# A change to a kernel

A Trainium2 kernel in raw Bass. Each change is traced through the code before it is run; then its result is given, and at the end why.

## The inputs

From the reference program:

~~~python
kernel_name = 'mk_macaron_d1_jaxref_r4_9d4e77'
~~~

The reference program's inputs, by name, type and shape:

~~~text
L0_attn_x: float32 [8, 512, 256]
L0_attn_weight: float32 [4096, 256]
L0_ffn_wqkv: float32 [2, 256, 1536]
L0_ffn_q_scale: float32 [2, 64]
L0_ffn_k_scale: float32 [2, 64]
L0_ffn_wo: float32 [2, 512, 256]
L0_ffn_ln_g: float32 [2, 256]
L0_ffn_ln_b: float32 [2, 256]
L0_ffn_w1: float32 [2, 256, 1364]
L0_ffn_b1: float32 [2, 1364]
L0_ffn_w2: float32 [2, 682, 256]
L0_ffn_b2: float32 [2, 256]
~~~

## The kernel

This version passes the check below. Parts that the changes do not touch are left out, as marked.

~~~python
from contextlib import ExitStack
import numpy as np
import concourse.bass as bass
from concourse import mybir
ALU = mybir.AluOpType
ACT = mybir.ActivationFunctionType
AX = mybir.AxisListType
F32 = mybir.dt.float32
F32R = mybir.dt.float32r
P = 128
B, N, D = 8, 512, 256
NT = N // P
KD = D // P
HEADS, DH = 8, 64
PAIRS = HEADS // 2
INNER = HEADS * DH
HID = int(D * 4 * 2 / 3)
FJ = HID // P
HR = HID - FJ * P
QK_SCALE = 8.0
EPS = 1e-5
LAYERS = 2
ROUNDS = LAYERS * B
GH = 16
GS = D // GH
# ... lines 26 to 32 left out
def rotary_tables():
    f = np.float32
    half = np.arange(0, DH, 2, dtype=f)
# ... lines 36 to 40 left out
    power = (t - f(N // 2)) / f(P // 2)
# ... lines 42 to 50 left out
def build(nc, ctx, x, g_w, wqkv, q_scale, k_scale, wo, ln_g, ln_b, w1, b1, w2, b2, tables, out):
    def sb(name, shape, dt=F32, c=ctx):
        return c.enter_context(nc.sbuf_tensor(name, shape, dt))
    def sem(name):
        return ctx.enter_context(nc.semaphore(name))
    def need(eng, s, value):
        if isinstance(value, int) and value <= 0:
            return
        eng.wait_ge(s, value)
    def need_apart(eng, *waits):
        for s, v in waits:
            need(eng, s, v)
            eng.sem_inc(S["apart"], 1)
    def f32(ap):
        return ap.bitcast(F32)
    stream = nc.dram_tensor("stream", (2 * ROUNDS, N, D), F32, kind="Internal").ap()
    x_mid = nc.dram_tensor("x_mid", (2, B, N, D), F32, kind="Internal").ap()
    def tokens(ap, row):
        if isinstance(row, int):
            return ap[row].rearrange("(t p) d -> p t d", p=P)
        return ap[bass.ds(row, 1)].rearrange("o (t p) d -> p (o t) d", p=P)
    ident = sb("ident", [P, P])
    mask = sb("mask", [P, 2 * P])
    minus_half = sb("minus_half", [P, 2 * HEADS])
# ... lines 75 to 78 left out
    wqkv_s = [sb(f"wqkv_{s}", [P, KD, 3 * INNER], F32R) for s in ("hi", "lo")]
    wo_s = [sb(f"wo_{s}", [P, PAIRS, D], F32R) for s in ("hi", "lo")]
    w1_s = [sb(f"w1_{s}", [P, KD, 2 * HID], F32R) for s in ("hi", "lo")]
    w2_s = [sb(f"w2_{s}", [P, FJ + 1, D], F32R) for s in ("hi", "lo")]
# ... lines 83 to 99 left out
    hT = [sb(f"hT_{s}", [P, KD, N], F32R, ffn_mem) for s in ("hi", "lo")]
    nT = [sb(f"nT_{s}", [P, KD, N], F32R, ffn_mem) for s in ("hi", "lo")]
    turned_qk = sb("turned_qk", [P, 2, 2, INNER], c=ffn_mem)
    m1 = [[turned_qk[:, w, r, :] for r in range(2)] for w in range(2)]
    qT = sb("qT", [P, PAIRS, N], c=ffn_mem)
    kT = sb("kT", [P, PAIRS, N], c=ffn_mem)
    v_s = [sb(f"v_{s}", [P, NT, PAIRS, 3 * DH], F32R, ffn_mem) for s in ("hi", "lo")]
    pT = [sb(f"pT_{s}", [P, 2, 7 * P], F32R, ffn_mem) for s in ("hi", "lo")]
    oT = [sb(f"oT_{s}", [P, 2, N], F32R, ffn_mem) for s in ("hi", "lo")]
    gate = sb("gate", [P, 2, N], c=ffn_mem)
    hid = sb("hid", [P, 2, N], c=ffn_mem)
    hid_r = sb("hid_r", [P, N], c=ffn_mem)
# ... lines 112 to 118 left out
    st = sb("st", [P, NT, 2, 6], c=ffn_mem)
    mv = sb("mv", [P, NT, 2], c=ffn_mem)
    ve = sb("ve", [P, NT], c=ffn_mem)
    rs = sb("rs", [P, NT], c=ffn_mem)
# ... lines 123 to 142 stand in the diff
    TB = [psum[:, 2, :], psum[:, 3, :]]
    AV = psum[:, 4, :]
    UB = psum[:, 5, :]
    ACC = [psum[:, 6, :], psum[:, 7, :]]
    names = """apart consts x0_in x0_stats x0_var x0_rs x0_z stage
        w_in0 w_in1 w_hi w_lo w_small rope_ok bias_mm bias_ok
        x_in x_stored shift_in xold_in
        pe_z pe_qkv pe_qk_t pe_s pe_p pe_av pe_wo pe_n pe_w1 pe_w2
        act_x act_z act_sq act_v act_qk act_exp act_p act_av act_n act_gate act_u
        dve_z dve_rope dve_sum dve_ssq dve_v dve_rq dve_add dve_red dve_s dve_nb dve_rz dve_p dve_av dve_wo
        dve_st dve_mv dve_var dve_n dve_nlo dve_hid dve_w2
        pool_r pool_q pool_m pool_k pool_n pool_rs pool_u
        g_in g_out g_st g_mv g_var g_rs g_y g_yhi g_ylo g_pack g_t g_tc g_s g_exp g_hi g_lo g_o g_ohi g_olo
        g_rz g_w g_acc g_st2 g_mv2 g_var2 g_rs2 g_z""".split()
    S = {n: sem(n) for n in names}
    def stage_end(eng, k):
        eng.drain().then_inc(S["stage"], 1)
        eng.wait_ge(S["stage"], 5 * (k + 1))
    block = ctx.enter_context(nc.Block())
    def rounds(eng, call, prep, a_round, w_a, w_f, last_f):
        n0 = call * ROUNDS
# ... lines 164 to 166 left out
        a_round(n0, f=None, final=False, nxt="first")
        a_round(n0 + 1, f=n0, final=False, nxt="loop0")
        with eng.Fori(n0 + 2, n0 + B) as n:
            a_round(n, f=n - 1, final=False, nxt="loop0")
        w_a(2 * call + 1)
        a_round(n0 + B, f=n0 + B - 1, final=False, nxt="loop1")
        w_f(2 * call + 1)
        with eng.Fori(n0 + B + 1, n0 + ROUNDS - 1) as n:
            a_round(n, f=n - 1, final=True, nxt="loop1")
        a_round(n0 + ROUNDS - 1, f=n0 + ROUNDS - 2, final=True, nxt=None)
        last_f(n0 + ROUNDS - 1)
# ... lines 178 to 182 left out
        return stage * (W_A + W_F) + (G_CHUNKS if stage >= 2 else 0)
    G_BASE = 2 * (W_A + W_F)
    CHUNK_DMAS = [1, 1, 1, 1, 1, 3] * 2 + [1] * G_CHUNKS + [1, 1, 1, 1, 1, 3] * 2
    def chunk_in(eng, k):
# ... lines 187 to 192 stand in the diff
            sp.dma_start(x_all[:, b * NT:(b + 1) * NT, :], tokens(x, b)).then_inc(S["x0_in"], 16)
        for b in range(B):
            sp.wait_ge(S["x0_z"], NT * (b + 1))
            sp.dma_start(tokens(stream, b), x_all[:, b * NT:(b + 1) * NT, :]).then_inc(S["x0_in"], 16)
        sp.wait_ge(S["x0_in"], 16 * 2 * B)
        stage_end(sp, 0)
        def chunk(k, dst_src):
            if k >= 2:
                sp.wait_ge(S["w_lo"], k - 1)
            for dst, src in dst_src:
                sp.dma_start(dst, src).then_inc(S[f"w_in{k % 2}"], 16)
        def w_a(stage):
            l, k = stage % LAYERS, w_base(stage)
            if stage:
                sp.wait_ge(S["pe_p"], 2 * HEADS * B * stage)
                sp.wait_ge(S["pe_s"], 2 * HEADS * B * stage)
            sp.dma_start(rope[:], tables).then_inc(S["w_small"], 16)
            for i, ap in enumerate((q_scale, k_scale)):
# ... lines 211 to 215 left out
        def w_f(stage):
            l, k = stage % LAYERS, w_base(stage) + W_A
            if stage % LAYERS:
                sp.wait_ge(S["pe_p"], 2 * HEADS * (B * stage + 1))
                sp.wait_ge(S["dve_w2"], 2 * B * stage)
# ... lines 221 to 223 left out
            for c in range(2):
                lo = HID * (1 - c)
# ... lines 226 to 235 left out
        def prep(n, stored):
# ... lines 237 to 239 left out
            need_apart(sp, *waits)
            sp.dma_start(xnext[:], tokens(stream, n)).then_inc(S["x_in"], 16)
        def f_part(m, final):
# ... lines 243 to 245 left out
            sp.dma_start(nrm[1:P, :, P:D], xmid[0:P - 1, :, P:D]).then_inc(S["shift_in"], 16)
            sp.dma_start(nrm[0:1, 1:NT, P:D], xmid[P - 1:P, 0:NT - 1, P:D]).then_inc(S["shift_in"], 16)
            return final
        def f_tail(m, final, call):
            if final:
                need_apart(sp, (S["pe_n"], KD * (m + 1)))
                before = x if call == 0 else x_mid[1]
                sp.dma_start(nrm[:], tokens(before, m - call * ROUNDS - B)).then_inc(S["xold_in"], 16)
            need_apart(sp, (S["dve_w2"], 2 * m + 2))
            if final:
                after = x_mid[0] if call == 0 else out
                sp.dma_start(tokens(after, m - call * ROUNDS - B), xmid[:]).then_inc(S["x_stored"], 16)
            else:
                sp.dma_start(tokens(stream, m + B), xmid[:]).then_inc(S["x_stored"], 16)
        for call in range(2):
            def a_round(n, f, final, nxt, call=call):
                if f is not None:
                    f_part(f, final)
                if nxt:
                    prep(n + 1, {"first": None, "loop0": 16 * (n - 1), "loop1": 16 * (n - 6)}[nxt])
                if f is not None:
# ... lines 267 to 270 left out
                sp.wait_ge(S["x_stored"], 16 * (m + 1))
                stage_end(sp, 1 + 2 * call)
            rounds(sp, call, prep, a_round, w_a, w_f, last_f)
            if call == 0:
# ... lines 275 to 287 stand in the diff
        nc.gpsimd.memset(ident[:], 0.0)
        nc.gpsimd.memset(mask[:], 0.0)
        nc.gpsimd.memset(half0[:], -0.5)
        nc.gpsimd.memset(minus_half[:], -0.5).then_inc(S["consts"], 1)
        pool.wait_ge(S["consts"], 1)
        nc.gpsimd.affine_select(out=ident[:], in_=ident[:], compare_op=ALU.not_equal, fill=1.0, base=0,
# ... lines 294 to 300 left out
        nc.gpsimd.tensor_tensor(rs0[:], ve0[:], half0[:], ALU.pow).then_inc(S["x0_rs"], 1)
# ... lines 302 to 308 left out
        def phase1(n, m):
            for step in PHASE1:
                kind, i = step[0], int(step[1])
                if kind == "k" and n is not None:
                    r = i % 2
                    pool.wait_ge(S["dve_rope"], 2 * (NT * n + i) + 1)
                    nc.gpsimd.tensor_tensor(m1[0][r], m1[0][r], m2[0][r], ALU.add).then_inc(S["pool_q"], 1)
                    pool.wait_ge(S["dve_rope"], 2 * (NT * n + i) + 2)
                    nc.gpsimd.tensor_tensor(m1[1][r], m1[1][r], m2[1][r], ALU.add).then_inc(S["pool_m"], 1)
# ... lines 318 to 324 left out
                    nc.gpsimd.tensor_tensor(kv, kv, rinv[:, i, HEADS:2 * HEADS].unsqueeze(2).to_broadcast([P, HEADS, DH]),
                                            ALU.mult).then_inc(S["pool_k"], 1)
                if m is None:
                    continue
                if kind == "v" and i == 0:
                    pool.wait_ge(S["dve_var"], m + 1)
                    nc.gpsimd.tensor_tensor(rs[:], ve[:], minus_half[:, 0:NT], ALU.pow).then_inc(S["pool_rs"], 1)
                if kind == "u":
                    hr, s = (hid[:, i % 2, :], P) if i < FJ else (hid_r[0:HR + 1, :], HR + 1)
                    pool.wait_ge(S["act_u"], (FJ + 1) * m + i + 1)
                    nc.gpsimd.tensor_tensor(pT[1][0:s, i % 2, 0:N], hr, f32(pT[0][0:s, i % 2, 0:N]), ALU.subtract
                                            ).then_inc(S["pool_u"], 1)
        def a_round(n, f, final, nxt):
            phase1(n, f)
            for h in range(HEADS):
                need_apart(pool, (S["dve_rz"], HEADS * n + h + 1))
                for i in range(NT):
                    a = P if i == 0 else 0
                    last = nc.gpsimd.tensor_scalar(probs[:, h % 3, i, a:], probs[:, h % 3, i, a:], rz[:, h, i:i + 1],
                                                   1.0, ALU.mult, ALU.mult)
                last.then_inc(S["pool_n"], 1)
        for call in range(2):
            def last_f(m, call=call):
                phase1(None, m)
# ... lines 349 to 367 stand in the diff
        copy = nc.scalar.copy
        stage_end(act, 0)
        def split_hi(k, outs):
            chunk_in(act, k)
            for o, i, scale in outs:
                if scale is None:
                    last = copy(o, i)
# ... lines 375 to 377 left out
        def w_a(stage):
            k = w_base(stage)
            need(act, S["pe_qkv"], 12 * B * stage)
            need(act, S["pe_wo"], PAIRS * B * stage)
            for kt in range(KD):
                split_hi(k + kt, [(wqkv_s[0][:, kt, :], WBUF[(k + kt) % 2], None)])
            split_hi(k + 2, [(wo_s[0][:].rearrange("p k d -> p (k d)"), WBUF[(k + 2) % 2][:, 0:PAIRS * D], None)])
# ... lines 385 to 395 left out
        def prep(n, stored):
            need(act, S["pe_qkv"], 12 * n)
            for half in range(KD):
                act.wait_ge(S["pe_z"], KD * n + half + 1)
                if half == 0:
                    copy(hT[0][:, 0, :], TB[0]).then_inc(S["act_z"], 1)
                else:
                    copy(hT[0][:, 1, 1:N], TB[1][:, 0:N - 1]).then_inc(S["act_z"], 1)
        def phase1(n, m):
            tb = 0
            for step in PHASE1:
                kind, i = step[0], int(step[1])
                if n is not None:
                    if kind == "q" and i == 0:
                        act.wait_ge(S["x_in"], 16 * (n + 1))
                        need(act, S["dve_wo"], 2 * n)
                        copy(xin[:], xnext[:]).then_inc(S["act_x"], 1)
# ... lines 413 to 425 left out
                    if kind in "QK":
# ... lines 427 to 429 left out
                        copy((qT, kT)[w][:, :, i * P:(i + 1) * P],
                             TB[(2 * i + w) % 2].rearrange("p (a q) -> p a q", a=PAIRS)).then_inc(S["act_qk"], 1)
                if m is not None:
                    if kind == "n":
                        need(act, S["pe_w1"], 12 * m)
                        for half in range(KD):
                            act.wait_ge(S["pe_n"], KD * m + half + 1)
                            copy(nT[0][:, half, :], TB[half]).then_inc(S["act_n"], 1)
# ... lines 438 to 444 left out
                    if kind == "u":
# ... lines 446 to 451 left out
                        copy(pT[0][0:s, i % 2, 0:N], hr).then_inc(S["act_u"], 1)
        def a_round(n, f, final, nxt):
            phase1(n, f)
            for s in range(SLOTS):
                if 0 <= s - 2 < HEADS:
                    h = s - 2
                    for half in range(2):
# ... lines 459 to 464 left out
                        copy(pT[0][:, h % 2, half * 4 * P:half * 4 * P + w], TB[half][:, 0:w]).then_inc(S["act_p"], 1)
                if s in AV_OUT:
# ... lines 467 to 470 left out
                    copy(oT[0][:, p % 2, :], AV).then_inc(S["act_av"], 1)
# ... lines 472 to 483 left out
        for call in range(2):
# ... lines 485 to 487 left out
            rounds(act, call, prep, a_round, w_a, w_f, last_f)
            if call == 0:
                for c in range(G_CHUNKS):
                    k = G_BASE + c
# ... lines 492 to 527 stand in the diff
        V = nc.vector
        for b in range(B):
            dve.wait_ge(S["x0_in"], 16 * B)
            for t in range(b * NT, (b + 1) * NT):
                V.bn_stats(st0[:, t, :], x_all[:, t, :]).then_inc(S["x0_stats"], 1)
        dve.wait_ge(S["x0_stats"], B * NT)
        for t in range(B * NT):
            V.bn_aggr(mv0[:, t, :], st0[:, t, :]).then_inc(S["x0_stats"], 1)
        dve.wait_ge(S["x0_stats"], 2 * B * NT)
        V.tensor_scalar(ve0[:], mv0[:, :, 1], EPS, None, ALU.add).then_inc(S["x0_var"], 1)
        dve.wait_ge(S["x0_rs"], 1)
        for t in range(B * NT):
            V.tensor_scalar(x_all[:, t, :], x_all[:, t, :], mv0[:, t, 0:1], rs0[:, t:t + 1], ALU.subtract, ALU.mult
                            ).then_inc(S["x0_z"], 1)
        stage_end(dve, 0)
        def split_lo(k, outs):
            dve.wait_ge(S["w_hi"], k + 1)
            for lo, hi, i, scale in outs:
# ... lines 546 to 590 left out
        def phase1(n, m, final):
            for step in PHASE1:
                kind, i = step[0], int(step[1])
                if n is not None:
                    if kind in "qk":
# ... lines 596 to 601 left out
                        src = RB[(3 * i + w) % 2]
# ... lines 603 to 610 left out
                    if kind == "v":
                        dve.wait_ge(S["act_v"], NT * n + i + 1)
                        v3 = [v[:, i].rearrange("p a (s d) -> p a s d", s=3)[:, :, ::2, :] for v in v_s]
                        V.tensor_tensor(v3[1], RB[(3 * i + 2) % 2].rearrange("p (a s d) -> p a s d", a=PAIRS, s=2),
                                        f32(v3[0]), ALU.subtract).then_inc(S["dve_v"], 1)
# ... lines 616 to 622 left out
                if m is not None:
                    if kind == "v" and i == 0:
                        need(dve, S["pe_n"], KD * m)
                        V.memset(nrm[0:1, 0, P:D], 0.0).then_inc(S["dve_st"], 1)
# ... lines 627 to 639 left out
                        V.tensor_scalar(ve[:], mv[:, :, 1], EPS, None, ALU.add).then_inc(S["dve_var"], 1)
# ... lines 641 to 653 left out
                    if kind == "a":
# ... lines 655 to 658 left out
                        V.scalar_tensor_tensor(hr, UB[0:s, :], b1t[0:s, 2 * i + 1:2 * i + 2], gate[0:s, i % 2, :],
                                               ALU.add, ALU.mult).then_inc(S["dve_hid"], 1)
                    if kind == "w" and i == FJ:
# ... lines 662 to 668 left out
                        if final:
                            dve.wait_ge(S["xold_in"], 16 * finals(m))
                            dve.wait_ge(S["dve_add"], 2 * finals(m))
                            for b in range(2):
                                xv = xmid[:, 2 * b:2 * b + 2, :].rearrange("p t d -> p (t d)")
                                V.scalar_tensor_tensor(xv, xv, 0.5, nrm[:, 2 * b:2 * b + 2, :].rearrange("p t d -> p (t d)"),
                                                       ALU.mult, ALU.add).then_inc(S["dve_w2"], 1)
        def a_round(n, f, final, nxt):
# ... lines 677 to 680 left out
            V.tensor_scalar(rq[:, 1], rinv[:, :, 0:HEADS], -QK_SCALE, None, ALU.mult).then_inc(S["dve_rq"], 1)
            for s in range(-1, SLOTS):
# ... lines 683 to 686 left out
                if 0 <= s - 2 < HEADS:
                    h = s - 2
                    for half in range(2):
                        dve.wait_ge(S["act_p"], 2 * (HEADS * n + h) + half + 1)
                        a, w = half * 4 * P, (4 - half) * P
                        V.tensor_tensor(pT[1][:, h % 2, a:a + w], TB[half][:, 0:w], f32(pT[0][:, h % 2, a:a + w]),
                                        ALU.subtract).then_inc(S["dve_p"], 1)
# ... lines 694 to 698 left out
                if s + 1 < HEADS:
                    h = s + 1
                    for half in range(2):
# ... lines 702 to 706 left out
                        need_apart(dve, *waits)
# ... lines 708 to 716 left out
                    V.tensor_tensor(nb[:, h, :], mx[:, h, :], rq[:, 1, :, h], ALU.mult).then_inc(S["dve_nb"], 1)
# ... lines 718 to 721 left out
            if f is not None:
                dve.wait_ge(S["x_stored"], 16 * n)
            for b in range(2):
                V.tensor_tensor(xmid[:, 2 * b:2 * b + 2, :].rearrange("p t d -> p (t d)"), ACC[b],
                                xin[:, 2 * b:2 * b + 2, :].rearrange("p t d -> p (t d)"), ALU.add
                                ).then_inc(S["dve_wo"], 1)
        for call in range(2):
            def finals(m, call=call):
                return m + 1 - B * (call + 1)
# ... lines 731 to 733 left out
            rounds(dve, call, prep, a_round, w_a, w_f, last_f)
            if call == 0:
                for c in range(G_CHUNKS):
                    k = G_BASE + c
# ... lines 738 to 809 stand in the diff
        mm, turn = nc.tensor.matmul, nc.tensor.transpose
        stage_end(pe, 0)
        def three(out_, lhs, rhs, start, stop, **kw):
            mm(out_, lhs[0], rhs[0], start=start, stop=False, **kw)
            mm(out_, lhs[1], rhs[0], start=False, stop=False, **kw)
            return mm(out_, lhs[0], rhs[1], start=False, stop=stop, **kw)
        def w_a(stage):
            weights_done(pe, w_base(stage) + W_A)
        def w_f(stage):
# ... lines 819 to 822 left out
            need(pe, S["dve_hid"], (FJ + 1) * B * stage)
            for j in range(FJ + 1):
                s = P if j < FJ else HR
                for c in range(2):
                    lo = HID * (1 - c) + j * P
# ... lines 828 to 841 left out
        def phase1(n, m):
            for step in PHASE1:
# ... lines 844 to 877 left out
                if m is not None:
# ... lines 879 to 885 left out
                    if kind in "ga":
# ... lines 887 to 894 left out
                        lo = HID * (1 - c) + i * P
# ... lines 896 to 910 left out
        def a_round(n, f, final, nxt):
            phase1(n, f)
            for s in range(-1, SLOTS):
# ... lines 914 to 950 left out
                if 0 <= s - 3 < HEADS:
# ... lines 952 to 958 left out
                    for j in range(NT):
                        w = 2 * P if j < NT - 1 else P
                        last = three(AV[:, j * P:j * P + w], [v[:, j, p, c:c + P] for v in v_s],
                                     [x_[:, h % 2, 2 * j * P:2 * j * P + w] for x_ in pT],
                                     h % 2 == 0 and j == 0, h % 2 == 1 and j == NT - 1, skip_group_check=True)
                    last.then_inc(S["pe_av"], 1)
                if s in AV_OUT:
                    p = AV_OUT.index(s)
                    pe.wait_ge(S["dve_av"], PAIRS * n + p + 1)
                    if p == 0 and f is not None:
                        pe.wait_ge(S["dve_w2"], 2 * (f + 1))
                    for t in range(NT):
                        last = three(ACC[t // 2][:, (t % 2) * D:(t % 2 + 1) * D],
                                     [o[:, p % 2, t * P:(t + 1) * P] for o in oT], [w_[:, p, :] for w_ in wo_s],
                                     p == 0 and t % 2 == 0, p == PAIRS - 1, skip_group_check=True)
                    last.then_inc(S["pe_wo"], 1)
        for call in range(2):
            def last_f(m, call=call):
                phase1(None, m)
                stage_end(pe, 1 + 2 * call)
# ... lines 979 to 1030 stand in the diff
def kernel(**inputs):
    import concourse.bacc as bacc
    from concourse.bass_utils import run_bass_kernel_spmd
    nc = bacc.Bacc("TRN2", target_bir_lowering=False, num_devices=1)
# ... lines 1035 to 1041 left out
    args.append(nc.dram_tensor("out", (B, N, D), F32, kind="ExternalOutput").ap())
# ... lines 1043 to 1045 left out
~~~

## The check

Each version is built for the chip and then run in the instruction-level simulator with its race detector on. The run must end, and the outputs must be finite and agree with the reference within bounds. A version can fail by a data race, a semaphore race, a deadlock, NaN or inf, wrong values, a read of memory that it has not written, or a refusal by the build. The simulator fills memory that was never written with NaN and refuses most reads of bytes that still belong to an earlier tile. The race detector takes semaphore waits and drains, with what follows from them, as order. Queue order serves between TensorE's matmuls and transposes, except in the row-tile case below; on another engine it does not order a compute instruction's write after an earlier compute instruction's read, whatever the distance. It also counts as data races, when nothing orders them, two engines on one PSUM bank and 32-partition quadrant, reads included; two matmuls from different row tiles of one tiling mode into one bank and quadrant; and two Pool instructions in which different Q7 cores both read or both write the same 16 partitions, the cores being counted from each operand's start partition. A wait on an engine's compute instruction covers its earlier compute instructions. Most reads of SBUF or PSUM bytes last written under another tensor's name are refused, padding included.

## Change 1, to the kernel above

~~~diff
--- before.py
+++ after.py
@@ -123,20 +123,24 @@
     ffn_mem.close()
     glb_mem = ExitStack()
     gw = [sb(f"gw_{s}", [P, GH * KD, D], F32R, glb_mem) for s in ("hi", "lo")]
-    gx = sb("gx", [P, NT, D], c=glb_mem)
-    gy = [sb(f"gy_{s}", [P, NT, D], F32R, glb_mem) for s in ("hi", "lo")]
+    gx = [sb(f"gx{r}", [P, NT, D], c=glb_mem) for r in range(2)]
+    flat_w1, flat_w2 = [[w_[:].rearrange("p k d -> p (k d)") for w_ in ws] for ws in (w1_s, w2_s)]
+    gy0 = [sb(f"gy_{s}", [P, NT, D], F32R, glb_mem)[:] for s in ("hi", "lo")]
+    gy = [gy0, [w_[:, 0:NT * D].rearrange("p (t d) -> p t d", d=D) for w_ in flat_w2]]
+    goT = [[w_[:, r * KD * N:(r + 1) * KD * N].rearrange("p (c n) -> p c n", n=N) for w_ in flat_w1]
+           for r in range(2)]
     ga = raw[:, 0:2 * NT * GH * GS].rearrange("p (s t h c g) -> p s t h c g", s=2, t=NT, h=GH // 4, c=4)
     gaT = sb("gaT", [P, 2, 2, N], F32R, glb_mem)
     ge = sb("ge", [P, 4, N], c=glb_mem)
     ges = [sb(f"ge_{s}", [P, 4, N], F32R, glb_mem) for s in ("hi", "lo")]
-    goT = [sb(f"goT_{s}", [P, KD, N], F32R, glb_mem) for s in ("hi", "lo")]
     gz = sb("gz", [P, GH, NT], c=glb_mem)
     grz = sb("grz", [P, GH, NT], c=glb_mem)
     gst = sb("gst", [P, NT, 6], c=glb_mem)
     gmv = sb("gmv", [P, NT, 2], c=glb_mem)
     gve = sb("gve", [P, NT], c=glb_mem)
     grs = sb("grs", [P, NT], c=glb_mem)
-    gn = ge[:, 0:2, :].rearrange("p a (b d) -> p (a b) d", d=D)
+    gn = sb("gn", [P, NT, D], c=glb_mem)
+    gout = sb("gout", [P, NT, D], c=glb_mem)
     glb_mem.close()
     psum = ctx.enter_context(nc.psum_tensor("psum", [P, 8, N], F32))
     RB = [psum[:, 0, :], psum[:, 1, :]]
@@ -187,6 +191,27 @@
         eng.wait_ge(S[f"w_in{k % 2}"], 16 * sum(CHUNK_DMAS[k % 2:k + 1:2]))
     def weights_done(eng, k):
         eng.wait_ge(S["w_lo"], k)
+    G_STEPS = GH * NT
+    def sequences(eng, body):
+        body(0, 0, "first")
+        with eng.Fori(0, B // 2 - 1) as pair:
+            body(2 * pair + 1, 1, "middle")
+            body(2 * pair + 2, 0, "middle")
+        body(B - 1, 1, "last")
+    def steps(which, tail):
+        return range(G_STEPS + (tail if which == "last" else 0))
+    def back(b, r, which, k, lag):
+        if k >= lag:
+            return (b, r, k - lag) if k - lag < G_STEPS else (None, None, None)
+        return (None, None, None) if which == "first" else (b - 1, 1 - r, k - lag + G_STEPS)
+    LAG_O = 2
+    LAG_W = LAG_O + NT
+    LAG_OUT = 5 - (NT - 1)
+    LAG_ADD = 11 - (NT - 1)
+    LAG_END = LAG_ADD + 1
+    TAIL = LAG_END + 4
+    NEXT_ST, NEXT_VAR, NEXT_POW, NEXT_N, NEXT_HI, NEXT_LO = 24, 26, 26, 28, 30, 32
+    END_ST, END_VAR, END_POW, END_N = LAG_END, LAG_END + 1, LAG_END + 1, LAG_END + 3
     @block.sync
     def _(sp):
         for b in range(B):
@@ -275,13 +300,22 @@
                 for c in range(G_CHUNKS):
                     chunk(G_BASE + c, [(WBUF[(G_BASE + c) % 2][:, 0:G_COLS * D].rearrange("p (k d) -> p k d", d=D),
                                         g_w[c * G_COLS * P:(c + 1) * G_COLS * P, :].rearrange("(k p) d -> p k d", p=P))])
-                with sp.Fori(0, B) as b:
-                    sp.dma_start(gx[:], tokens(x_mid[0], b)).then_inc(S["g_in"], 16)
+                for b in range(2):
+                    sp.dma_start(gx[b][:], tokens(x_mid[0], b)).then_inc(S["g_in"], 16)
+                def store(b, r):
                     need_apart(sp, (S["g_acc"], NT * GH * (b + 1)))
-                    sp.dma_start(tokens(x_mid[1], b), gx[:]).then_inc(S["g_out"], 16)
-                    need_apart(sp, (S["g_z"], NT * (b + 1)))
-                    sp.dma_start(tokens(stream, b + ROUNDS), gn[:]).then_inc(S["g_out"], 16)
-                    need_apart(sp, (S["g_out"], 32 * (b + 1)))
+                    sp.dma_start(tokens(x_mid[1], b), gx[r][:]).then_inc(S["g_out"], 16)
+                    need_apart(sp, (S["g_z"], b + 1))
+                    sp.dma_start(tokens(stream, b + ROUNDS), gout[:]).then_inc(S["g_out"], 16)
+                def sequence(b, r, which):
+                    if which != "first":
+                        store(b - 1, 1 - r)
+                        if which != "last":
+                            need_apart(sp, (S["g_out"], 32 * b))
+                            sp.dma_start(gx[1 - r][:], tokens(x_mid[0], b + 1)).then_inc(S["g_in"], 16)
+                sequences(sp, sequence)
+                store(B - 1, 1)
+                sp.wait_ge(S["g_out"], 32 * B)
                 stage_end(sp, 2)
     @block.gpsimd
     def _(pool):
@@ -349,19 +383,24 @@
                 stage_end(pool, 1 + 2 * call)
             rounds(pool, call, prep, a_round, w_a, w_f, last_f)
             if call == 0:
-                with pool.Fori(0, B) as b:
-                    pool.wait_ge(S["g_var"], b + 1)
-                    nc.gpsimd.tensor_tensor(grs[:], gve[:], minus_half[:, 0:NT], ALU.pow).then_inc(S["g_rs"], 1)
-                    for h in range(GH):
-                        for t in range(NT):
-                            k = h * NT + t
-                            pool.wait_ge(S["g_hi"], GH * NT * b + k + 1)
-                            if k >= 4:
-                                pool.wait_ge(S["g_o"], GH * NT * b + k - 3)
+                def power(s_in, s_out, b):
+                    pool.wait_ge(S[s_in], b + 1)
+                    nc.gpsimd.tensor_tensor(grs[:], gve[:], minus_half[:, 0:NT], ALU.pow).then_inc(S[s_out], 1)
+                def sequence(b, r, which):
+                    for k in steps(which, TAIL):
+                        if k < G_STEPS:
+                            pool.wait_ge(S["g_hi"], G_STEPS * b + k + 1)
+                            if which != "first" or k >= 4:
+                                pool.wait_ge(S["g_o"], KD * (G_STEPS * b + k - 3))
                             nc.gpsimd.tensor_tensor(ges[1][:, k % 4, :], ge[:, k % 4, :], f32(ges[0][:, k % 4, :]),
                                                     ALU.subtract).then_inc(S["g_lo"], 1)
-                    pool.wait_ge(S["g_var2"], b + 1)
-                    nc.gpsimd.tensor_tensor(grs[:], gve[:], minus_half[:, 0:NT], ALU.pow).then_inc(S["g_rs2"], 1)
+                        if k == NEXT_POW and which != "last":
+                            power("g_var", "g_rs", b + 1)
+                        c, _, kk = back(b, r, which, k, END_POW)
+                        if kk == G_STEPS - 1:
+                            power("g_var2", "g_rs2", c)
+                power("g_var", "g_rs", 0)
+                sequences(pool, sequence)
                 stage_end(pool, 2)
     @block.scalar
     def _(act):
@@ -492,36 +531,43 @@
                     split_hi(k, [(gw[0][:, c * G_COLS:(c + 1) * G_COLS, :].rearrange("p k d -> p (k d)"),
                                   WBUF[k % 2][:, 0:G_COLS * D], None)])
                 weights_done(act, G_BASE + G_CHUNKS)
-                with act.Fori(0, B) as b:
+                def y_hi(b, r):
                     act.wait_ge(S["g_y"], b + 1)
-                    copy(gy[0][:].rearrange("p t d -> p (t d)"), gn.rearrange("p t d -> p (t d)")).then_inc(S["g_yhi"], 1)
-                    def turned(pp):
-                        for side in range(2):
-                            act.wait_ge(S["g_t"], GH * b + 2 * pp + side + 1)
-                            if pp >= 2:
-                                act.wait_ge(S["g_s"], GH * NT * b + 8 * (pp - 1))
-                            copy(gaT[:, pp % 2, side, :], TB[side]).then_inc(S["g_tc"], 1)
-                    def out_hi(h):
-                        act.wait_ge(S["g_o"], NT * (GH * b + h) + NT)
-                        if h >= 1:
-                            act.wait_ge(S["g_w"], GH * b + h)
-                        for c in range(KD):
-                            copy(goT[0][:, c, :], psum[:, 4 + c, :]).then_inc(S["g_ohi"], 1)
-                    turned(0)
-                    for k in range(GH * NT + 2):
-                        if k % 8 == 2 and k // 8 + 1 < GH // 2:
-                            turned(k // 8 + 1)
-                        if k < GH * NT:
+                    need(act, S["g_o"], KD * G_STEPS * (b - 1))
+                    copy(gy[r][0].rearrange("p t d -> p (t d)"), gn[:].rearrange("p t d -> p (t d)")
+                         ).then_inc(S["g_yhi"], 1)
+                def turned(b, pp):
+                    for side in range(2):
+                        act.wait_ge(S["g_t"], GH * b + 2 * pp + side + 1)
+                        need(act, S["g_s"], G_STEPS * b + 8 * (pp - 1))
+                        copy(gaT[:, pp % 2, side, :], TB[side]).then_inc(S["g_tc"], 1)
+                def sequence(b, r, which):
+                    for k in steps(which, TAIL):
+                        if k % 8 == 2 and k < G_STEPS:
+                            pp = k // 8 + 1
+                            if pp < GH // 2:
+                                turned(b, pp)
+                            elif which != "last":
+                                turned(b + 1, 0)
+                        if k < G_STEPS:
                             h, t = k // NT, k % NT
-                            act.wait_ge(S["g_s"], GH * NT * b + k + 1)
-                            if k == 0:
-                                act.wait_ge(S["g_ylo"], b + 1)
-                            if k >= 4:
-                                act.wait_ge(S["g_lo"], GH * NT * b + k - 3)
+                            act.wait_ge(S["g_s"], G_STEPS * b + k + 1)
+                            if which != "first" or k >= 4:
+                                act.wait_ge(S["g_lo"], G_STEPS * b + k - 3)
                             nc.scalar.activation(ge[:, k % 4, :], RB[k % 2], ACT.Exp, scale=GSCALE,
                                                  accum_out=gz[:, h, t:t + 1]).then_inc(S["g_exp"], 1)
-                        if k >= 5 and (k - 5) % 4 == 0:
-                            out_hi((k - 5) // 4)
+                        c, _, kk = back(b, r, which, k, LAG_OUT)
+                        if kk is not None and kk % NT == NT - 1:
+                            h = kk // NT
+                            for half in range(KD):
+                                act.wait_ge(S["g_o"], KD * (NT * (GH * c + h) + NT - 1) + half + 1)
+                                need(act, S["g_w"], GH * c + h - 1)
+                                copy(goT[h % 2][0][:, half, :], psum[:, 4 + half, :]).then_inc(S["g_ohi"], 1)
+                        if k == NEXT_HI and which != "last":
+                            y_hi(b + 1, 1 - r)
+                y_hi(0, 0)
+                turned(0, 0)
+                sequences(act, sequence)
                 stage_end(act, 2)
     @block.vector
     def _(dve):
@@ -738,72 +784,95 @@
                     g2 = [g[:, c * G_COLS:(c + 1) * G_COLS, :].rearrange("p k d -> p (k d)") for g in gw]
                     split_lo(k, [(g2[1], g2[0], WBUF[k % 2][:, 0:G_COLS * D], None)])
                 dve.wait_ge(S["w_lo"], G_BASE + G_CHUNKS)
-                with dve.Fori(0, B) as b:
-                    def norm(src, sems, done):
-                        st_, mv_, var_, rs_ = sems
-                        for t in range(NT):
-                            last = V.bn_stats(gst[:, t, :], src[:, t, :])
-                        last.then_inc(S[st_], 1)
-                        need_apart(dve, (S[st_], b + 1))
-                        for t in range(NT):
-                            last = V.bn_aggr(gmv[:, t, :], gst[:, t, :])
-                        last.then_inc(S[mv_], 1)
-                        dve.wait_ge(S[mv_], b + 1)
-                        V.tensor_scalar(gve[:], gmv[:, :, 1], EPS, None, ALU.add).then_inc(S[var_], 1)
-                        dve.wait_ge(S[rs_], b + 1)
-                        for t in range(NT):
-                            last = V.tensor_scalar(gn[:, t, :], src[:, t, :], gmv[:, t, 0:1], grs[:, t:t + 1],
-                                                   ALU.subtract, ALU.mult)
-                            if done == "g_z":
-                                last.then_inc(S["g_z"], 1)
-                        if done != "g_z":
-                            last.then_inc(S[done], 1)
-                    dve.wait_ge(S["g_in"], 16 * (b + 1))
-                    norm(gx, ("g_st", "g_mv", "g_var", "g_rs"), "g_y")
+                def statistics(b, src, s_st, s_mv):
+                    for t in range(NT):
+                        last = V.bn_stats(gst[:, t, :], src[:, t, :])
+                    last.then_inc(S[s_st], 1)
+                    need_apart(dve, (S[s_st], b + 1))
+                    for t in range(NT):
+                        last = V.bn_aggr(gmv[:, t, :], gst[:, t, :])
+                    last.then_inc(S[s_mv], 1)
+                def variance(b, s_mv, s_var):
+                    dve.wait_ge(S[s_mv], b + 1)
+                    V.tensor_scalar(gve[:], gmv[:, :, 1], EPS, None, ALU.add).then_inc(S[s_var], 1)
+                def normalise(b, dst, src, s_rs, done):
+                    dve.wait_ge(S[s_rs], b + 1)
+                    for t in range(NT):
+                        last = V.tensor_scalar(dst[:, t, :], src[:, t, :], gmv[:, t, 0:1], grs[:, t:t + 1],
+                                               ALU.subtract, ALU.mult)
+                    last.then_inc(S[done], 1)
+                def y_lo(b, r):
                     dve.wait_ge(S["g_yhi"], b + 1)
-                    dve.wait_ge(S["g_y"], b + 1)
-                    V.tensor_tensor(gy[1][:].rearrange("p t d -> p (t d)"), gn.rearrange("p t d -> p (t d)"),
-                                    f32(gy[0][:].rearrange("p t d -> p (t d)")), ALU.subtract).then_inc(S["g_ylo"], 1)
+                    V.tensor_tensor(gy[r][1].rearrange("p t d -> p (t d)"), gn[:].rearrange("p t d -> p (t d)"),
+                                    f32(gy[r][0].rearrange("p t d -> p (t d)")), ALU.subtract).then_inc(S["g_ylo"], 1)
+                def pack(b, r, quarter):
                     dve.wait_ge(S["g_ylo"], b + 1)
-                    def add_head(h):
-                        dve.wait_ge(S["g_w"], GH * b + h + 1)
-                        dve.wait_ge(S["g_rz"], GH * b + h + 1)
-                        if h:
-                            dve.wait_ge(S["g_acc"], NT * (GH * b + h))
-                        for t in range(NT):
-                            V.scalar_tensor_tensor(gx[:, t, :], ACC[t // 2][:, (t % 2) * D:(t % 2 + 1) * D],
-                                                   grz[:, h, t:t + 1], gx[:, t, :], ALU.mult, ALU.add
-                                                   ).then_inc(S["g_acc"], 1)
-                    def pack(quarter):
-                        if quarter:
-                            dve.wait_ge(S["g_t"], GH * b + 4 * quarter)
-                        cols = slice(quarter * 4 * GS, (quarter + 1) * 4 * GS)
-                        for side, parts in enumerate(((0, 1, 0, 1), (0, 0, 1, 1))):
-                            for c, part in enumerate(parts):
-                                last = V.tensor_copy(ga[:, side, :, :, c, :],
-                                                     f32(gy[part][:, :, cols]).rearrange("p t (h g) -> p t h g", g=GS))
-                        last.then_inc(S["g_pack"], 1)
-                    pack(0)
-                    for k in range(GH * NT + 8):
-                        if k < GH * NT:
-                            dve.wait_ge(S["g_exp"], GH * NT * b + k + 1)
-                            if k >= 4:
-                                dve.wait_ge(S["g_o"], GH * NT * b + k - 3)
+                    need(dve, S["g_t"], GH * b + 4 * quarter)
+                    cols = slice(quarter * 4 * GS, (quarter + 1) * 4 * GS)
+                    for side, parts in enumerate(((0, 1, 0, 1), (0, 0, 1, 1))):
+                        for c, part in enumerate(parts):
+                            last = V.tensor_copy(ga[:, side, :, :, c, :],
+                                                 f32(gy[r][part][:, :, cols]).rearrange("p t (h g) -> p t h g", g=GS))
+                    last.then_inc(S["g_pack"], 1)
+                def sequence(b, r, which):
+                    for k in steps(which, TAIL):
+                        if k < G_STEPS:
+                            dve.wait_ge(S["g_exp"], G_STEPS * b + k + 1)
+                            if which != "first" or k >= 4:
+                                dve.wait_ge(S["g_o"], KD * (G_STEPS * b + k - 3))
                             V.tensor_copy(ges[0][:, k % 4, :], ge[:, k % 4, :]).then_inc(S["g_hi"], 1)
-                        if k % 16 == 4 and k // 16 < 3:
-                            pack(k // 16 + 1)
-                        if k >= 5 and (k - 5) % 4 == 0 and (k - 5) // 4 < GH:
-                            h = (k - 5) // 4
+                        if k % 16 == 4 and k < G_STEPS:
+                            quarter = k // 16 + 1
+                            if quarter < 4:
+                                pack(b, r, quarter)
+                            elif which != "last":
+                                pack(b + 1, 1 - r, 0)
+                        c, _, kk = back(b, r, which, k, LAG_OUT)
+                        if kk is not None and kk % NT == NT - 1:
+                            h = kk // NT
                             V.reciprocal(grz[:, h, :], gz[:, h, :]).then_inc(S["g_rz"], 1)
-                            for c in range(KD):
-                                dve.wait_ge(S["g_ohi"], KD * (GH * b + h) + c + 1)
-                                V.tensor_tensor(goT[1][:, c, :], psum[:, 4 + c, :], f32(goT[0][:, c, :]), ALU.subtract
-                                                ).then_inc(S["g_olo"], 1)
-                        if k >= 11 and (k - 11) % 4 == 0 and (k - 11) // 4 < GH:
-                            h = (k - 11) // 4
-                            add_head(h)
-                    dve.wait_ge(S["g_acc"], GH * NT * (b + 1))
-                    norm(gx, ("g_st2", "g_mv2", "g_var2", "g_rs2"), "g_z")
+                            for half in range(KD):
+                                dve.wait_ge(S["g_ohi"], KD * (GH * c + h) + half + 1)
+                                V.tensor_tensor(goT[h % 2][1][:, half, :], psum[:, 4 + half, :],
+                                                f32(goT[h % 2][0][:, half, :]), ALU.subtract).then_inc(S["g_olo"], 1)
+                        c, q, kk = back(b, r, which, k, LAG_ADD)
+                        if kk is not None and kk % NT == NT - 1:
+                            h = kk // NT
+                            dve.wait_ge(S["g_w"], GH * c + h + 1)
+                            dve.wait_ge(S["g_rz"], GH * c + h + 1)
+                            need(dve, S["g_acc"], NT * (GH * c + h))
+                            for t in range(NT):
+                                V.scalar_tensor_tensor(gx[q][:, t, :], ACC[t // 2][:, (t % 2) * D:(t % 2 + 1) * D],
+                                                       grz[:, h, t:t + 1], gx[q][:, t, :], ALU.mult, ALU.add
+                                                       ).then_inc(S["g_acc"], 1)
+                        c, q, kk = back(b, r, which, k, END_ST)
+                        if kk == G_STEPS - 1:
+                            dve.wait_ge(S["g_acc"], NT * GH * (c + 1))
+                            statistics(c, gx[q], "g_st2", "g_mv2")
+                        c, q, kk = back(b, r, which, k, END_VAR)
+                        if kk == G_STEPS - 1:
+                            variance(c, "g_mv2", "g_var2")
+                        c, q, kk = back(b, r, which, k, END_N)
+                        if kk == G_STEPS - 1:
+                            need(dve, S["g_out"], 32 * c)
+                            normalise(c, gout, gx[q], "g_rs2", "g_z")
+                        if which != "last":
+                            if k == NEXT_ST:
+                                dve.wait_ge(S["g_in"], 16 * (b + 2))
+                                statistics(b + 1, gx[1 - r], "g_st", "g_mv")
+                            if k == NEXT_VAR:
+                                variance(b + 1, "g_mv", "g_var")
+                            if k == NEXT_N:
+                                normalise(b + 1, gn, gx[1 - r], "g_rs", "g_y")
+                            if k == NEXT_LO:
+                                y_lo(b + 1, 1 - r)
+                dve.wait_ge(S["g_in"], 16 * 2)
+                statistics(0, gx[0], "g_st", "g_mv")
+                variance(0, "g_mv", "g_var")
+                normalise(0, gn, gx[0], "g_rs", "g_y")
+                y_lo(0, 0)
+                pack(0, 0, 0)
+                sequences(dve, sequence)
                 stage_end(dve, 2)
     @block.tensor
     def _(pe):
@@ -979,52 +1048,55 @@
             rounds(pe, call, prep, a_round, w_a, w_f, last_f)
             if call == 0:
                 weights_done(pe, G_BASE + G_CHUNKS)
-                with pe.Fori(0, B) as b:
-                    def turn_pair(pp):
-                        pe.wait_ge(S["g_pack"], 4 * b + pp // 2 + 1)
-                        for side in range(2):
-                            if pp:
-                                pe.wait_ge(S["g_tc"], GH * b + 2 * (pp - 1) + side + 1)
-                            for t in range(NT):
-                                last = turn(TB[side][:, t * P:(t + 1) * P],
-                                            ga[:, side, t, 2 * (pp % 2):2 * (pp % 2) + 2].rearrange("p h c g -> p (h c g)"),
-                                            ident[:])
-                            last.then_inc(S["g_t"], 1)
-                    def project(h):
-                        pe.wait_ge(S["g_olo"], KD * (GH * b + h) + 2)
-                        if h:
-                            pe.wait_ge(S["g_acc"], NT * (GH * b + h))
+                def turn_pair(b, pp):
+                    pe.wait_ge(S["g_pack"], 4 * b + pp // 2 + 1)
+                    for side in range(2):
+                        need(pe, S["g_tc"], GH * b + 2 * (pp - 1) + side + 1)
                         for t in range(NT):
-                            for c in range(KD):
-                                last = three(ACC[t // 2][:, (t % 2) * D:(t % 2 + 1) * D],
-                                             [o[:, c, t * P:(t + 1) * P] for o in goT], [g[:, h * KD + c, :] for g in gw],
-                                             t % 2 == 0 and c == 0, c == KD - 1, skip_group_check=True)
-                        last.then_inc(S["g_w"], 1)
-                    turn_pair(0)
-                    for k in range(GH * NT + 2):
-                        if k % 8 == 1 and k // 8 + 1 < GH // 2:
-                            turn_pair(k // 8 + 1)
-                        if k < GH * NT:
+                            last = turn(TB[side][:, t * P:(t + 1) * P],
+                                        ga[:, side, t, 2 * (pp % 2):2 * (pp % 2) + 2].rearrange("p h c g -> p (h c g)"),
+                                        ident[:])
+                        last.then_inc(S["g_t"], 1)
+                def sequence(b, r, which):
+                    for k in steps(which, TAIL):
+                        if k % 8 == 1 and k < G_STEPS:
+                            pp = k // 8 + 1
+                            if pp < GH // 2:
+                                turn_pair(b, pp)
+                            elif which != "last":
+                                turn_pair(b + 1, 0)
+                        if k < G_STEPS:
                             h, t = k // NT, k % NT
                             rows = slice((h % 2) * 4 * GS, (h % 2 + 1) * 4 * GS)
                             if k % 8 == 0:
                                 pe.wait_ge(S["g_tc"], GH * b + 2 * (h // 2) + 2)
-                            if k >= 2:
-                                pe.wait_ge(S["g_exp"], GH * NT * b + k - 1)
+                            if which != "first" or k >= 2:
+                                pe.wait_ge(S["g_exp"], G_STEPS * b + k - 1)
                             mm(RB[k % 2], gaT[rows, (h // 2) % 2, 0, t * P:(t + 1) * P], gaT[rows, (h // 2) % 2, 1, :],
                                start=True, stop=True).then_inc(S["g_s"], 1)
-                        if k >= 2:
-                            h, t = (k - 2) // NT, (k - 2) % NT
-                            pe.wait_ge(S["g_lo"], GH * NT * b + k - 1)
-                            if t == 0 and h:
-                                need(pe, S["g_olo"], KD * (GH * b + h))
-                            for c in range(KD):
-                                last = three(psum[:, 4 + c, :], [y[:, t, c * P:(c + 1) * P] for y in gy],
-                                             [e[:, (k - 2) % 4, :] for e in ges], t == 0, t == NT - 1)
-                            last.then_inc(S["g_o"], 1)
-                            if t == NT - 1 and h:
-                                project(h - 1)
-                    project(GH - 1)
+                        c, q, kk = back(b, r, which, k, LAG_O)
+                        if kk is not None:
+                            h, t = kk // NT, kk % NT
+                            pe.wait_ge(S["g_lo"], G_STEPS * c + kk + 1)
+                            for half in range(KD):
+                                if t == 0:
+                                    need(pe, S["g_olo"], KD * (GH * c + h - 1) + half + 1)
+                                three(psum[:, 4 + half, :], [y[:, t, half * P:(half + 1) * P] for y in gy[q]],
+                                      [e[:, kk % 4, :] for e in ges], t == 0, t == NT - 1).then_inc(S["g_o"], 1)
+                        c, _, kk = back(b, r, which, k, LAG_W)
+                        if kk is not None and kk % NT == NT - 1:
+                            h = kk // NT
+                            need(pe, S["g_acc"], NT * (GH * c + h))
+                            for half in range(KD):
+                                pe.wait_ge(S["g_olo"], KD * (GH * c + h) + half + 1)
+                                for t in range(NT):
+                                    last = three(ACC[t // 2][:, (t % 2) * D:(t % 2 + 1) * D],
+                                                 [o[:, half, t * P:(t + 1) * P] for o in goT[h % 2]],
+                                                 [g[:, h * KD + half, :] for g in gw],
+                                                 t % 2 == 0 and half == 0, half == KD - 1, skip_group_check=True)
+                            last.then_inc(S["g_w"], 1)
+                turn_pair(0, 0)
+                sequences(pe, sequence)
                 stage_end(pe, 2)
 INPUTS = ["L0_attn_x", "L0_attn_weight", "L0_ffn_wqkv", "L0_ffn_q_scale", "L0_ffn_k_scale", "L0_ffn_wo",
           "L0_ffn_ln_g", "L0_ffn_ln_b", "L0_ffn_w1", "L0_ffn_b1", "L0_ffn_w2", "L0_ffn_b2"]
~~~

### Trace

1. Inventory, in diff order.
   - Buffers: gx becomes two tiles. gy[1] is a view of w2_s and goT[0..1] are views of w1_s. gn and gout become own tiles.
   - Helpers: `sequences`, `steps`, `back` and the LAG constants carry work of sequence b-1 into body b.
   - SP: two prefetches, `store`, reload, semaphores g_in and g_out.
   - Pool: `power` moves into the loop.
   - ACT: `y_hi`, `turned`, per-half copies from banks 4 and 5.
   - DVE: statistics, variance, normalise, packs and adds are spread over steps.
   - PE: g_o counts per half, and projection is half-outer.

2. Shapes. HID = 682 and FJ = 5. w1_s holds 2·1364 = 2728 elements, and goT needs 2·1024. w2_s holds 6·256 = 1536, and gy[1] needs 1024. Both views fit and keep the tensors' names. goT is written by `copy(goT[h % 2][0]...)` and the `g_olo` subtraction before `three` reads it. Old FFN readers lie behind `stage_end(…, 1)`, and call 1's weight splits lie behind `stage_end(…, 2)`. The net growth is 4096 bytes: gx +4096, gn and gout +8192, goT -8192. The total cannot be formed, because lines 75-118 are partly left out.

3. Loop trips. LAG_OUT is 2, LAG_ADD 8, LAG_END 9, TAIL 13. Fori runs pair = 0..2, so bodies are 0, 1..6, 7 with r alternating. In body 1, k=0, `back(…, LAG_O)` gives (0, 0, 62). In body 7, k runs to 76, and END_N = 12 for kk=63 falls at k=75, inside the range.

4. Does the score path hold? `mm(RB[k % 2]...)` waits for g_exp at 64b+k-1, so the exp of step k-2 has left the bank. ge[k%4] is rewritten after g_lo reaches 64b+k-3, and ges after g_o reaches 2(64b+k-3). At body 1, k=0 these are 63, 61 and 122, so step 60 of body 0 has finished.

5. Turns. `turn_pair(b + 1, 0)` at k=57 needs g_pack 4(b+1)+1, from the DVE pack at k=52. That pack waits g_ylo b+2 (k=32) and g_t 16(b+1), met by the turn at k=49. ACT copies pair 0 at k=58 after g_s 64(b+1)-8, so pair 6, which used the same gaT half, is done. No cycle appears.

6. Banks 4 and 5. g_o for head h, last step, half e is 2(4(16c+h)+3)+e+1, exactly ACT's wait. DVE reads after g_ohi, and PE restarts a bank after that half's g_olo. For head 0 of c=0 the waits are at most 0 and skipped. goT[h%2] is overwritten only after g_w 16c+h-1, when head h-2 has been projected.

7. Projection order. With half outer, t=0 starts bank 6 and t=1 finds cleared bits and overwrites; t=2 starts bank 7; half 1 adds. This matches the has_written rule on the Trainium skill's PSUM page. The wait g_acc 4(16c+h) frees ACC. PE step 4h+9 needs DVE steps 4h+5 and 4h+7, and DVE waits g_w at 4h+11, so there is no deadlock.

8. gy reuse. `y_hi(b+1, 1-r)` waits g_o 128·b, so sequence b-1 has finished with gy[1-r]. y_lo follows g_yhi. gn is rewritten in a later body, after the pack waited g_ylo and after g_yhi, which covers both readers.

9. Statistics scratch. Does END's normalise (body b, k=11), reading gmv, precede the bn_aggr at k=24? DVE's `g_acc` waits for later adds cover it, and so does `g_in` 16(b+2), which follows SP's g_z wait. grs is rewritten by Pool after a g_var or g_var2 of a later DVE instruction. Both close.

10. g_in. The two prefetches share one semaphore, and DVE waits for 32, all of them. The reload in body b waits g_out 32b, then raises g_in to 16(b+2), the value expected at k=24. Only one load is then in flight.

11. g_out. Each `store(c)` issues two DMAs, gx[c%2] then gout, 16 each. DVE has `need(dve, S["g_out"], 32 * c)` before rewriting gout. Can store(c)'s own first DMA help meet that wait? For c from 1 to 6, SP in body c executed `need_apart(sp, (S["g_out"], 32 * b))` before going on, so store(c) starts with 32c already complete; for c=0 that count is 0. For c=3 the semaphore is 96 before either DMA of store(3) is issued. Closed for those.

12. c=7 differs. Body 7 runs `store(b - 1, 1 - r)`, that is store(6), and the g_out wait stands under `if which != "last"`, so it is skipped. Then `store(B - 1, 1)` waits g_acc 512 and issues the gx[1] store. Up to three DMAs now raise g_out from 192: gx of 6, gout of 6, gx of 7. DVE at k=75 waits g_out 224. That is met by gx6 + gout6, but also by gx6 + gx7, or by partial counts from all three.

13. Does another wait order gout6 before gx7? gx7 is held only by g_acc 512, which follows adds of head 15 and says nothing of a DMA's completion. DVE's previous g_out wait, in body 7 at k=11, is 192. SP's final 256 comes later. Issue order does not help: the Trainium skill's DMA page says completion is not FIFO per issuing engine, and that two DMAs in flight on one semaphore can fill each other's count. The rewrite of gout by `normalise(7, gout, …)` is thus not safely behind the DMA read of gout for sequence 6.

14. Is it met in practice? gout6 is issued near k=11 of body 7 and gx7 near k=72, so the run gives the right order and values. Only an analysis of order objects, first at the ambiguous wait, a semaphore race; a data race on gout is the second form of the same fault.

15. Weighing. Space and initial padding in call 1 cannot be settled from the printed lines. All other handoffs close. The forecast is a semaphore race on g_out at 224 in the last sequence, with some chance that the detector credits the increments as they came and the version passes.

Verdict before the run: it fails with a semaphore race (chance of passing: 36 in 100).

### Result

The version failed with a semaphore race.

~~~text
SemaphoreRace: DVE (I-13787) waits for semaphore $170 g_out >= 224, which can be met by SP (I-377) (incremented it to 208), SP (I-380) (incremented it to 224) and also by SP (I-380) (incremented it to 224), SP (I-383) (incremented it to 240): on hardware the wait may pass after either.
~~~

## Trying a fix

Step 12 found it: I-377 (208), I-380 (224) and I-383 (240) are the stores of gx 6, gout 6 and gx 7, and DVE's wait for 224 belongs to `END_N` with c=7. The repair must make SP wait for 224 before issuing gx 7.

~~~diff
--- before.py
+++ after.py
@@ -311,6 +311,6 @@
                     if which != "first":
                         store(b - 1, 1 - r)
+                        need_apart(sp, (S["g_out"], 32 * b))
                         if which != "last":
-                            need_apart(sp, (S["g_out"], 32 * b))
                             sp.dma_start(gx[1 - r][:], tokens(x_mid[0], b + 1)).then_inc(S["g_in"], 16)
                 sequences(sp, sequence)
~~~

In body 7 SP now waits for 32 · 7 = 224 after `store(6)`, so the increments of `store(7)` follow those that DVE's wait counts. Both stores of sequence 6 are already issued, so no cycle arises. No buffer changes, and g_in has only one reload in flight at a time. The remaining risk is a hidden data race, or values in call 1 that rest on unprinted lines. Chance of passing: 87 in 100.

The patched version passed the check.

The run confirms that `need_apart(sp, (S["g_out"], 32 * b))`, now executed in body 7 too, closes the race; the patched version was not run on a chip. It cures the fault, and gives up only letting the last gx store be in flight with those of sequence 6. The "must" in the cause is too strong: a count of gout stores alone would also serve. The wait could also stand just before `store(B - 1, 1)`.

## Why change 1 failed

The rule comes from the Trainium skill's DMA page: DMAs in flight on one semaphore can fill each other's count. Later increments are safe once they are ordered after the wait or after the increments that it counted. Before the change, every trip ended with `need_apart(sp, (S["g_out"], 32 * (b + 1)))`, and the next load raised g_in, for which DVE waited before it rewrote gn.

On a chip the same wait could pass with the gout store unfinished, since DMAs do not complete in issue order, and `normalise` would overwrite bytes still being read. Likely rare, as the gout store is issued some 60 steps earlier; not run.

The trace in hindsight. Steps 11 to 13 decided it: closed for c ≤ 6, then open at c=7. Step 4's counts of 63, 61 and 122 hold on recount. Step 2's space total and step 15's initial padding rested on left-out lines; the patched version passes with the same tiles, which settles both for the check. Step 15's doubt whether the detector credits the increments as they came is settled: it does not.

To carry over. When two DMA streams share a semaphore and one trip of a loop skips the wait that drained it, recount on that trip which increments in flight can meet each remaining wait.
